# A change to a kernel

A Trainium2 kernel in raw Bass. Each change is traced through the code before it is run; then its result is given, and at the end why.

## The inputs

From the reference program:

~~~python
kernel_name = 'mk_flamingo_gated_d1_seqx_r4_5d6da5'
~~~

The reference program's inputs, by name, type and shape:

~~~text
x: float32 [4, 1024, 256]
ctx_1024: float32 [4, 154, 256]
g_xattn: float32 [1]
g_ffn: float32 [1]
L0_xattn_Wk: float32 [256, 256]
L0_xattn_Wv: float32 [256, 256]
L0_xattn_Wq: float32 [256, 256]
L0_xattn_Wo: float32 [256, 256]
L0_xattn_p_params: float32 [16, 9]
L0_ffn_gate_w: float32 [8, 256]
L0_ffn_correction_bias: float32 [8]
L0_ffn_Wg: float32 [8, 256, 128]
L0_ffn_Wu: float32 [8, 256, 128]
L0_ffn_Wd: float32 [8, 128, 256]
L0_ffn_Wg_s: float32 [256, 128]
L0_ffn_Wu_s: float32 [256, 128]
L0_ffn_Wd_s: float32 [128, 256]
~~~

## The kernel

This version passes the check below. Parts that the changes do not touch are left out, as marked.

~~~python
from contextlib import ExitStack
import concourse.bass as bass
import numpy as np
from concourse import mybir
F32 = mybir.dt.float32
F32R = mybir.dt.float32r
ALU = mybir.AluOpType
ACT = mybir.ActivationFunctionType
AX_X = mybir.AxisListType.X
P = 128
B, S, D = 4, 1024, 256
KL = 154
K1 = KL - P
KPAD = 160
H, HD = 16, 16
DIST = 4
E, I = 8, 128
NT = S // P
C = D // P
HALF = 512
NSTK = H // 2
PAIR = 2 * KL
SW = PAIR + 2 * DIST
NG = H // 4
SCALE = HD ** -0.5
EPS = 1e-5
NEG = -1e30
NE1 = E + 1
ROUTE_SCALE = 2.5
CONST = {}
# ... lines 31 to 36 left out
NKEPT = CONST["ident"][0]
NCONST = _at
# ... lines 39 to 41 left out
    def put(name, value):
        lo, hi = CONST[name]
        c[:, lo:hi] = value
# ... lines 45 to 64 left out
def attention(nc, outer, ctx, x1, tg, t):
    def sb(name, shape, dt=F32, where=ctx):
        return where.enter_context(nc.sbuf_tensor(name, shape, dt))
    def sem(name):
        return outer.enter_context(nc.semaphore(name))
    TU = NT // 2
# ... lines 71 to 84 left out
    def con(name, p0=0, p1=P):
        lo, hi = CONST[name]
        return cst[p0:p1, lo:hi]
# ... lines 88 to 108 left out
    den_d = nc.dram_tensor("den_d", (4, NG * HALF), F32).ap()
    rden_d = nc.dram_tensor("rden_d", (4, NG * HALF), F32).ap()
    W = [ctx.enter_context(nc.psum_tensor(f"work{i}", [P, HALF], F32)) for i in range(2)]
    SM = ctx.enter_context(nc.psum_tensor("smax", [P, 2, HALF], F32))
    STP = ctx.enter_context(nc.psum_tensor("sT", [P, 2, HALF], F32))
    ST = [STP[:, i, :] for i in range(2)]
    M_START = (SM, STP)
    OT = [ctx.enter_context(nc.psum_tensor(f"oT{i}", [P, HALF], F32)) for i in range(2)]
# ... lines 117 to 133 left out
    NI = 20
    NW0, NWORK = 13, 18
    X_USE, V_USE, Q_USE, K_USE, M_USE, Y_USE = (0, 11), 2, (3, 13), 5, (8, 15), (9, 16)
    K_PARTS = (range(0, 3), range(3, 6), range(6, 8))
    K_STEP, K_READ = (12, 13, 13, 14, 15, 16, 17, 17), (14, 17, 18)
    M0, NM = 3, TU * NSTK // 2
    def m_tile(h, p):
        return (0, 2, 1, 3)[p // NG] if h == 0 else TU + p // NG
    def m_stacks(p):
        s = 2 * (0, 2, 1, 3)[p % NG]
        return slice(s, s + 2)
    def body(unit, b, first=False, last=False):
        unit(b, 0, not first, not last)
        unit(b, 1, True, not last)
    def batches(eng, unit):
        body(unit, 0, first=True)
        with eng.Fori(0, B - 2) as k:
            body(unit, k + 1)
        body(unit, B - 1, last=True)
    def scores_done(eng):
        eng.wait_ge(st_ps, NI * 2 * B)
    def exp_done(eng):
        eng.wait_ge(exp_s, NI * 2 * B)
    def raw_done(eng):
        eng.wait_ge(raw_s, NG * 2 * B)
    def residual_done(eng):
        eng.wait_ge(work_free, NW0 + NWORK * B + Y_USE[0] + 2)
# ... lines 161 to 171 left out
        def q_stack(h, part):
            n = slice(h * HALF, (h + 1) * HALF)
            for r, src in enumerate((qh, ql, qh)):
                for i in (2 * part, 2 * part + 1):
                    sp.dma_start(qs[32 * r:32 * r + 32, i::4, n].bitcast(F32),
                                 src[32 * i:32 * i + 32, :, :].bitcast(F32)).then_inc(qs_in[h][part], 16)
        def k_stack(g):
            sp.dma_start(ks[0:96, 2 * g:2 * g + 2, :].bitcast(F32), km[:, 2 * g:2 * g + 2, 0:PAIR].bitcast(F32))\
                .then_inc(ks_in[g], 16)
        def m_stack(b, h):
            q0 = HALF // 2 if h == 0 else 0
            sp.wait_ge(mT_s, 2 * b + h + 1)
            sp.dma_start(qs[96:128, :, h * HALF + q0:(h + 1) * HALF].bitcast(F32),
                         mt[:, q0:HALF].unsqueeze(1).broadcast_to([32, NSTK, HALF - q0]).bitcast(F32)).then_inc(ms_in, 16)
# ... lines 186 to 250 left out
        def rstd_of(u):
            pool.wait_ge(mv_s, TU * (u + 1))
            nc.gpsimd.tensor_tensor(veps[:], mv[:, :, 1], con("eps"), ALU.add).then_inc(veps_s, 1)
            pool.wait_ge(veps_s, u + 1)
            nc.gpsimd.tensor_tensor(rstd[:], veps[:], con("mhalf"), ALU.pow).then_inc(rstd_s, 1)
        def short_chunk(b):
            pool.wait_ge(kl_s, 2 * (b + 1))
            pool.nop().then_inc(waited, 1)
            for par in range(2):
                src = km[:, par::2, 0:PAIR].rearrange("p s (j k) -> p s j k", j=2)[:, :, :, P:KL]
                dst = k2[0:96, par::2, :].rearrange("p s (q k) -> p s q k", q=4)[:, :, 2 * par:2 * par + 2, 0:K1]
                nc.gpsimd.tensor_copy(dst, src).then_inc(k2_s, 1)
        def values(use):
            pool.wait_ge(work_free, use + 1)
            pool.nop().then_inc(waited, 1)
            nc.gpsimd.tensor_copy(va[:, :, 0:HD], vs[:, 0:D].rearrange("p (h d) -> p h d", h=H)).then_inc(v_s, 1)
            strip = con("strip").unsqueeze(1).unsqueeze(3).broadcast_to([P, NG, 4, HD])
            nc.gpsimd.tensor_tensor(vb[:, :, :, 0:HD], strip,
                                    vs[:, D:D + 64].rearrange("p (g d) -> p g d", g=NG).unsqueeze(2)
                                    .broadcast_to([P, NG, 4, HD]), ALU.mult).then_inc(v_s, 1)
# ... lines 271 to 299 left out
        def unit(b, h, carry, ahead):
            u = 2 * b + h
            if ahead:
                rstd_of(u + 2)
            if carry and h == 0:
                pool.wait_ge(pv_ps, NG * u)
                values(NW0 + NWORK * (b - 1) + V_USE)
            if h == 1 and ahead:
                near(b + 1, False)
                pool.wait_ge(st_ps, NI * (u + 1))
                short_chunk(b + 1)
# ... lines 311 to 316 left out
    def scalar(act):
# ... lines 318 to 321 left out
        def constants_late():
            nc.scalar.copy(cmask[:], raw[:, 1, P:2 * P]).then_inc(const_set, 1)
            act.wait_ge(rel_set, 3)
            for r, src in enumerate((relh, relh, rell)):
                nc.scalar.copy(km[32 * r:32 * r + 32, :, PAIR:SW],
                               src[0:32, :, :].rearrange("p j d -> p (j d)").unsqueeze(1)
                               .broadcast_to([32, NSTK, 2 * DIST])).then_inc(const_set, 1)
        def selectors():
            act.wait_ge(pool_set, 4)
            for par in range(2):
                nc.scalar.copy(k2[96:128, par::2, :].rearrange("p s (q k) -> p s q k", q=4)[:, :, 2 * par:2 * par + 2, 0:K1],
                               con("head", 96, 128).rearrange("p (s j) -> p s j", j=2)[:, par::2, :].unsqueeze(3)
                               .broadcast_to([32, NG, 2, K1])).then_inc(const_set, 1)
            nc.scalar.copy(ks[96:128, :, :].rearrange("p s (j k) -> p s j k", j=2),
                           con("head", 96, 128).rearrange("p (s j) -> p s j", j=2).unsqueeze(3)
                           .broadcast_to([32, NSTK, 2, KL])).then_inc(const_set, 1)
        def x_hi(u, use):
            for c in range(C):
                act.wait_ge(xT_ps, 2 * u + c + 1)
                nc.scalar.copy(xth[:, c, :], W[(use + c) % 2][:]).then_inc(xT_hi, 1)
        def k_hi(b, start):
            act.wait_ge(kp_s, 3 * (b + 1))
            if not start:
                act.wait_ge(sm_ps, 2 * NM * b)
                act.wait_ge(k2_s, 2 * b)
                for g in range(NG):
                    act.wait_ge(ks_in[g], 16 * b)
            for j in range(2):
                nc.scalar.mul(km[:, :, j * KL:(j + 1) * KL], kp, con("odd", 0, 96)[:, j:j + 1]).then_inc(kh_s, 1)
        def q_out(u, use, chunks=range(C)):
            for c in chunks:
                act.wait_ge(q_ps, 2 * u + c + 1)
                nc.scalar.copy(qh[:, c, :], W[(use + c) % 2][:]).then_inc(q_hi, 1)
        def near(b, p, bank=SM):
            act.wait_ge(sm_ps, 2 * NM * b + p + 1)
            nc.scalar.copy(sx[:, m_tile(0, p), m_stacks(p), :], bank[:, :, 0:SW]).then_inc(sx_s, 1)
        def raw_out(u, g, start=False):
            act.wait_ge(pv_ps, NG * u + g + 1)
            if not start:
                act.wait_ge(at_s, 2 * (u - 1) + g % 2 + 1)
            nc.scalar.copy(raw[:, g, :], OT[g % 2][:]).then_inc(raw_s, 1)
        def unit(b, h, carry, ahead):
            u = 2 * b + h
            for i in range(NI):
# ... lines 366 to 373 left out
                if i == 6 and ahead:
                    x_hi(u + 2, NW0 + X_USE[h])
                if i == 11 and ahead:
                    for part in range(2):
# ... lines 378 to 387 left out
                if ahead and h == 0 and i == 19:
                    k_hi(b + 1, False)
        x_hi(0, 0)
        q_out(0, 2)
        constants_late()
        k_hi(0, True)
        x_hi(1, 8)
        selectors()
        for part in range(2):
# ... lines 397 to 403 left out
    def vector(dve):
# ... lines 405 to 409 left out
        def norm_stats(b, h):
            u = 2 * b + h
            for i in range(TU):
                nc.vector.bn_stats(stats[:, i, :], x1[:, b * NT + TU * h + i, :]).then_inc(stat_s, 1)
            dve.wait_ge(stat_s, TU * (u + 1))
            dve.nop().then_inc(waited, 1)
            for i in range(TU):
                nc.vector.bn_aggr(mv[:, i, :], stats[:, i, :]).then_inc(mv_s, 1)
        def normalised(b, h, start=False):
            u = 2 * b + h
            dve.wait_ge(rstd_s, u + 1)
            if not start:
                dve.wait_ge(xT_ps, 2 * u)
            for i in range(TU):
                nc.vector.tensor_scalar(xn[:, i, :], x1[:, b * NT + TU * h + i, :], mv[:, i, 0:1], rstd[:, i:i + 1],
                                        ALU.subtract, ALU.mult).then_inc(xn_s, 1)
        def x_lo(u, use):
            for c in range(C):
                dve.wait_ge(xT_hi, 2 * u + c + 1)
                nc.vector.tensor_tensor(xtl[:, c, :], W[(use + c) % 2][:], xth[:, c, :], ALU.subtract)\
                    .then_inc(work_free, 1)
        def q_lo(u, use, chunks=range(C)):
            for c in chunks:
                dve.wait_ge(q_hi, 2 * u + c + 1)
                nc.vector.tensor_tensor(ql[:, c, :], W[(use + c) % 2][:], qh[:, c, :], ALU.subtract)\
                    .then_inc(work_free, 1)
        def k_in(b, use, part):
            stk = K_PARTS[part]
            dve.wait_ge(k_ps, 3 * b + part + 1)
            nc.vector.tensor_scalar(kp[:, stk.start:stk.stop, :],
                                    W[use % 2][0:96, 0:len(stk) * KL].rearrange("p (s k) -> p s k", s=len(stk)),
                                    rel[0:96, 2 * DIST:], None, ALU.add).then_inc(kp_s, 1)
            dve.wait_ge(kp_s, 3 * b + part + 1)
            nc.vector.nop().then_inc(work_free, 1)
        def v_in(b, use, start):
            dve.wait_ge(v_ps, b + 1)
            if not start:
                dve.wait_ge(v_s, 2 * b)
            nc.vector.tensor_copy(vs[:], W[use % 2][:, 0:D + 64]).then_inc(work_free, 1)
        def k_lo(b):
            for j in range(2):
                lo = km[64:96, :, j * KL:(j + 1) * KL]
                dve.wait_ge(kh_s, 2 * b + j + 1)
                nc.vector.scalar_tensor_tensor(lo, kp[64:96, :, :], con("odd", 64, 96)[:, j:j + 1], lo,
                                               ALU.mult, ALU.subtract).then_inc(kl_s, 1)
        def maximum(b, h, p, bank=SM):
            dve.wait_ge(sm_ps, NM * (2 * b + h) + p + 1)
            stk = m_stacks(p)
            nc.vector.reduce_max(mx[:, m_tile(h, p), 2 * stk.start:2 * stk.stop].rearrange("p (s j) -> p s j", s=2),
                                 bank[:, :, 0:PAIR].rearrange("p s (j k) -> p s j k", j=2), AX_X).then_inc(mx_s, 1)
        def by_stack(ap):
            return ap.rearrange("p (s j) k -> p s j k", j=2)
        def over(ap, n):
            return ap.rearrange("p (s j) -> p s j", j=2).unsqueeze(3).broadcast_to([P, NSTK, 2, n])
        def tile0(b, part):
            keys = sx[:, 0, :, 0:PAIR].rearrange("p s (j k) -> p s j k", j=2)[:, :, :, 0:P]
            if part == 0:
                dve.wait_ge(d_s, 3 * b + 1)
                nc.vector.tensor_tensor(keys, keys, by_stack(d0[:]), ALU.add).then_inc(sadd_s, 1)
            elif part == 1:
                dve.wait_ge(sadd_s, 4 * b + 1)
                nc.vector.reduce_max(mx[:, 0, :], keys, AX_X).then_inc(sadd_s, 1)
            else:
                dve.wait_ge(sadd_s, 4 * b + 2)
                nc.vector.tensor_tensor(keys, keys, over(mx[:, 0, :], P), ALU.subtract).then_inc(sub_s, 1)
# ... lines 475 to 489 left out
        def minus_max(b, h, start=False):
            r = slice(2 if h == 0 else TU, TU * (h + 1))
            dve.wait_ge(mx_s, 24 * b + (8 if h == 0 else 24))
            if not start:
                dve.wait_ge(mT_ps, 2 * b + h)
            nc.vector.tensor_scalar(nm[:, r, 0:H].bitcast(F32R), mx[:, r, :], -1.0, None, ALU.mult).then_inc(nmh_s, 1)
            dve.wait_ge(nmh_s, 2 * b + h + 1)
            nc.vector.scalar_tensor_tensor(nm[:, r, H:2 * H], mx[:, r, :], -1.0, nm[:, r, 0:H],
                                           ALU.mult, ALU.subtract).then_inc(nm_s, 1)
        def max_out(b, h, use, start=False):
            u = 2 * b + h
            q0 = HALF // 2 if h == 0 else 0
            dve.wait_ge(mT_ps, u + 1)
            if not start:
                dve.wait_ge(ms_in, 16 * u)
            nc.vector.tensor_copy(mt[:, q0:HALF], W[use % 2][0:32, q0:HALF]).then_inc(mT_s, 1)
            dve.wait_ge(mT_s, u + 1)
            nc.vector.nop().then_inc(work_free, 1)
        def reciprocals(u):
            dve.wait_ge(den_in, 16 * (u + 1))
            nc.vector.reciprocal(dent[:], dent[:]).then_inc(rden_s, 1)
        def divide(u, groups=range(2)):
            dve.wait_ge(rden_in, 128 * (u + 1))
            dve.wait_ge(shift_in, 64 * (u + 1))
            for g in groups:
                nc.vector.tensor_tensor(at[:, g, :], raw[:, g, :], at[:, g, :], ALU.mult).then_inc(at_s, 1)
        def residual(b, h, pr, use):
            dve.wait_ge(y_ps, 2 * (2 * b + h) + pr + 1)
            tile = b * NT + TU * h + 2 * pr
            xs = x1[:, bass.ds(tile, 2), :]
            nc.vector.scalar_tensor_tensor(xs, W[use % 2][:].rearrange("p (t d) -> p t d", t=2), tg[:, 0:1], xs,
                                           ALU.mult, ALU.add).then_inc(work_free, 1)
        def unused(n, b, use):
            dve.wait_ge(work_free, NW0 + NWORK * b + use)
            dve.sem_inc(work_free, n)
        def unit(b, h, carry, ahead):
# ... lines 526 to 528 left out
            for i in range(NI):
# ... lines 530 to 536 left out
                if i == 6 and ahead:
                    x_lo(u + 2, NW0 + X_USE[h])
                if i in K_READ and ahead and h == 0:
                    part = K_READ.index(i)
# ... lines 541 to 586 left out
        normalised(0, 0, start=True)
        x_lo(0, 0)
        norm_stats(0, 1)
        q_lo(0, 2)
# ... lines 591 to 594 left out
        k_lo(0)
        x_lo(1, 8)
        q_lo(1, 10)
        for p in range(NM):
# ... lines 599 to 611 left out
        def last_residual():
            unused(Y_USE[0], B, 0)
            for pr in range(2):
                residual(B - 1, 1, pr, NW0 + Y_USE[0] + pr)
        return lambda: reciprocals(2 * B - 1), lambda: divide(2 * B - 1), last_residual
    def tensor(pe):
# ... lines 618 to 621 left out
        def work(b, use):
            pe.wait_ge(work_free, NW0 + NWORK * b + use - 1)
            return W[(NW0 + use) % 2]
        START = NWORK - NW0
        def transposes(u, b, use, chunks=range(C)):
            for c in chunks:
                if not (isinstance(u, int) and u == 0):
                    pe.wait_ge(work_free, NW0 + NWORK * b + use + c - 1)
                w = W[(NW0 + use + c) % 2]
                pe.wait_ge(xn_s, TU * (u + 1))
                for j in range(TU):
                    last_one = nc.tensor.transpose(w[:, j * P:(j + 1) * P], xn[:, j, c * P:(c + 1) * P], ident)
                last_one.then_inc(xT_ps, 1)
        def keys(b, use_b, use, stacks=range(NSTK)):
            for s in stacks:
                part, k = s // 3, s % 3
                if k == 0:
                    pe.wait_ge(c_in, 16 * (b + 1))
                    pe.wait_ge(work_free, NW0 + NWORK * use_b + use + part - 1)
                for c in range(C):
                    last_one = nc.tensor.matmul(W[(NW0 + use + part) % 2][0:96, k * KL:(k + 1) * KL], wk[:, c, s, :],
                                                ctxb[:, c, 0:KL], start=(c == 0), stop=(c == C - 1))
                if s + 1 == K_PARTS[part].stop:
                    last_one.then_inc(k_ps, 1)
# ... lines 646 to 661 left out
        def queries(use_b, x_use, use, pieces=range(4)):
            for m, c in (divmod(piece, C) for piece in pieces):
                if c == 0:
                    pe.wait_ge(work_free, NW0 + NWORK * use_b + x_use + 2)
                    pe.wait_ge(work_free, NW0 + NWORK * use_b + use + m - 1)
                w = W[(NW0 + use + m) % 2]
                for k, (wa, xa) in enumerate(((wql, xth), (wqh, xtl), (wqh, xth))):
                    last_one = nc.tensor.matmul(w[:], wa[:, c, m * P:(m + 1) * P], xa[:, c, :],
                                                start=(c == 0 and k == 0), stop=(c == C - 1 and k == 2))
                if c == C - 1:
                    last_one.then_inc(q_ps, 1)
# ... lines 673 to 691 left out
        def pair_scores(tile, p, bank):
            width = SW if tile < 2 else PAIR
            stk = m_stacks(p)
            for k, s in enumerate(range(stk.start, stk.stop)):
                last_one = nc.tensor.matmul(bank[:, k, 0:width], qs[0:96, s, tile * P:(tile + 1) * P], km[:, s, 0:width],
                                            start=True, stop=True)
                if tile == 0:
                    last_one = nc.tensor.matmul(bank[:, k, 0:PAIR].rearrange("p (j k) -> p j k", j=2)[:, :, 0:P], idr[:],
                                                cmask[:].unsqueeze(1).broadcast_to([P, 2, P]), start=False, stop=True,
                                                skip_group_check=True)
            last_one.then_inc(sm_ps, 1)
        def max_T(b, h, use_b, use):
            w = work(use_b, use)
            pe.wait_ge(nm_s, 2 * b + h + 1)
            for j in range(2 - 2 * h, TU):
                last_one = nc.tensor.transpose(w[0:32, j * P:(j + 1) * P], nm[:, TU * h + j, :], ident)
            last_one.then_inc(mT_ps, 1)
# ... lines 709 to 742 left out
            if i % 2 == 0:
                pe.wait_ge(exp_s, NI * u + 5 * g + 4 + short)
            if i == 0:
                if not (start and g < 2):
                    pe.wait_ge(raw_s, NG * u + g - 1)
                if h == 0 and g == 0:
                    pe.wait_ge(v_s, 2 * (b + 1))
            q0 = P if h == 0 and short else 0
            for j in (2 * (i % 2), 2 * (i % 2) + 1):
                e = ex[:, g % 2, 4 if short else j, q0:HALF]
                v = vb[:, g, j, :] if short else va[:, 4 * g + j, :]
                last_one = nc.tensor.matmul(OT[g % 2][32 * j:32 * j + 32, q0:HALF], v, e, start=not short, stop=bool(short))
            if i == 3:
                last_one.then_inc(pv_ps, 1)
        def project(b, h, pr, use_b, use):
            pe.wait_ge(at_s, 2 * (2 * b + h + 1))
            w = work(use_b, use)
            for k in range(2):
                j = 2 * pr + k
                for g in range(2):
                    last_one = nc.tensor.matmul(w[:, k * D:(k + 1) * D], at[:, g, j * P:(j + 1) * P], wo[:, g, :],
                                                start=(g == 0), stop=(g == 1))
            last_one.then_inc(y_ps, 1)
        def unit(b, h, carry, ahead):
            u = 2 * b + h
            start = h == 0 and not carry
            for i in range(NI):
                score(b, h, i, start)
                if i in (1, 2, 3, 4) and carry:
                    values(b - 1 + h, 1 - h, NG - 1, i - 1)
                if i > 5 and i % 5 > 0:
                    values(b, h, i // 5 - 1, i % 5 - 1, start)
                if 0 <= i - M0 < NM and (h == 0 or ahead):
                    max_scores(b + h, 1 - h, i - M0)
                if i in (5, 6) and ahead:
                    transposes(u + 2, b, X_USE[h], (i - 5,))
                if i in (7, 8) and ahead and h == 0:
                    values_in(b + 1, b, V_USE, ((0, 1), (2, 3, 4))[i - 7])
                if i in (9, 10, 11, 12) and ahead:
                    queries(b, X_USE[h], Q_USE[h], (i - 9,))
                if ahead and h == 0:
                    keys(b + 1, b, K_USE, [s for s in range(NSTK) if K_STEP[s] == i])
                if i == 19:
                    if h == 0 or ahead:
                        max_T(b + h, 1 - h, b, M_USE[h])
                    if carry:
                        for pr in range(2):
                            project(b - 1 + h, 1 - h, pr, b, Y_USE[h] + pr)
        transposes(0, -1, START)
        queries(-1, START, START + 2)
        keys(0, -1, START + 4)
        values_in(0, -1, START + 7)
        transposes(1, -1, START + 8)
        queries(-1, START + 8, START + 10)
        pe.wait_ge(pool_set, 5)
        pe.wait_ge(const_set, 5)
        for p in range(NM):
            if p in (0, 2):
                pe.wait_ge(qs_in[0][p // 2], 16 * 6)
            if p == 0:
                pe.wait_ge(kl_s, 2)
            if 2 <= p < 6:
                pe.wait_ge(sx_s, p - 1)
            elif 6 <= p < 10:
                pe.wait_ge(mx_s, p - 5)
            elif 10 <= p < 14:
                pe.wait_ge(sx_s, p - 5)
            elif p >= 14:
                pe.wait_ge(mx_s, p - 9)
            pair_scores(m_tile(0, p), p, M_START[p % 2])
        max_T(0, 0, -1, START + 12)
        pe.wait_ge(const_set, 8)
        batches(pe, unit)
        for i in range(4):
            values(B - 1, 1, NG - 1, i)
        def finish():
            for pr in range(2):
                project(B - 1, 1, pr, B, Y_USE[0] + pr)
        return finish
    return sync, gpsimd, scalar, vector, tensor, scores_done, exp_done, raw_done, residual_done
def experts(nc, ctx, x1, tg, t, out, attend):
    (attend_sync, attend_gpsimd, attend_scalar, attend_vector, attend_tensor, scores_done, exp_done, raw_done,
     residual_done) = attend
    def sb(name, shape, dt=F32):
        return ctx.enter_context(nc.sbuf_tensor(name, shape, dt))
    def sem(name):
        return ctx.enter_context(nc.semaphore(name))
    TB = HALF // P
    NBLK = B * S // HALF
    NR = 2 * E + 1
    XW = 2 * C * I + D
    wx = sb("wx", [P, NE1, XW])
    cst = sb("cst2", [P, NCONST])
    def con(name, p0=0, p1=P):
        lo, hi = CONST[name]
        return cst[p0:p1, lo:hi]
    bias = sb("bias", [P, E])
    gw = sb("gw", [P, C, E])
    gwh, gwl = sb("gwh", [P, C, E], F32R), sb("gwl", [P, C, E], F32R)
    gst = sb("gst", [P, C, P], F32R)
    wxh, wxl = sb("wxh", [P, NE1, XW], F32R), sb("wxl", [P, NE1, XW], F32R)
    selr = sb("selr", [NR, NE1, P], F32R)
    stats, mv = sb("stats2", [P, TB, 6]), sb("mv2", [P, TB, 2])
    veps, rstd = sb("veps2", [P, TB]), sb("rstd2", [P, TB])
    xn = sb("xn2", [P, TB, D])
    xh, xl = sb("x2h", [P, 2, C, HALF], F32R), sb("x2l", [P, 2, C, HALF], F32R)
    lgT = sb("lgT", [2 * E, HALF])
    sc = sb("sc", [P, TB, E])
    scc = sb("scc", [P, TB, E])
    gs = sb("gs", [P, TB, E // 2])
    g_gt, g_eq = sb("g_gt", [P, TB, 4, 4]), sb("g_eq", [P, TB, 4, 4])
    rank_g, rank_e = sb("rank_g", [P, TB, 4]), sb("rank_e", [P, TB, E])
    vch = sb("vch", [P, TB, E])
    e_gt, e_eq = sb("e_gt", [P, TB, E, E]), sb("e_eq", [P, TB, E, E])
    wsel = sb("wsel", [P, TB, E])
    winv = sb("winv", [P, TB])
    cw = sb("cw", [P, TB, E])
    cwc = sb("cwc", [P, TB, NR])
    cwt = sb("cwt", [NR, 2, HALF], F32R)
    R = 3
    sg = sb("sg", [P, R, HALF])
    hh, hl = sb("hh", [P, R, HALF], F32R), sb("hl", [P, R, HALF], F32R)
    def bank(name):
        return ctx.enter_context(nc.psum_tensor(name, [P, HALF], F32))
    PY = [bank("py0"), bank("py1")]
    PG = [bank("pg0"), bank("pg1")]
    PM, PC = bank("pm"), bank("pc")
    PU = [bank("pu0"), bank("pu1")]
    w_in, c_in = [sem(f"wx_in{e}") for e in range(NE1)], sem("const_in")
    w_hi, w_lo, gst_s, tab_s = sem("wx_hi"), sem("wx_lo"), sem("router_set"), sem("tables_set")
    stat_s, mv_s, veps_s, rstd_s, xn_s = sem("stat_b"), sem("mv_b"), sem("veps_b"), sem("rstd_b"), sem("xn_b")
    t_ps, t_hi, misc_free = sem("xT_ps_b"), sem("xT_hi_b"), sem("misc_free")
    gl_ps, lgT_s, lg_ps, sc_s = sem("router_ps"), sem("router_out"), sem("logits_ps"), sem("scores_set")
    route, ct_ps = sem("route_step"), sem("cwT_ps")
    sg_s, gu_ps, gu_free, cb_ps, h_done = sem("silu_set"), sem("gate_up_ps"), sem("gate_up_free"), sem("cw_ps"), sem("hidden_done")
    waited = sem("waited_b")
    hh_s, hl_done, hid_free = sem("hidden_hi"), sem("hidden_lo_done"), sem("hidden_free")
    fin_s, out_s, y_ps = sem("fin"), sem("out_stored"), sem("y_ps_b")
    block = ctx.enter_context(nc.Block())
    RG = 2
    PER = 2 * NE1
    NROUTE = 20
    LAST = NBLK // 2 - 1
    def turns(eng, item):
        item(0, 0, False)
        item(0, 1, False)
        with eng.Fori(0, LAST) as k:
            for i in range(2, PER + 2):
                item(k, i, False)
        for i in range(2, PER):
            item(LAST, i, True)
    def place(k, i, last):
        return 2 * k + i // NE1, i % NE1, not (last and i >= NE1)
    @block.sync
    def _(sp):
        def load_weights():
            for dst, src in ((cst[:], t["cst"]), (bias[:], t["bias"]), (gw[:], t["gw"])):
                sp.dma_start(dst, src).then_inc(c_in, 16)
            for e in range(NE1):
                sp.dma_start(wx[:, e, :], t["wx"][:, e, :]).then_inc(w_in[e], 16)
        attend_sync(sp, load_weights)
        with sp.Fori(0, NBLK) as n:
            sp.wait_ge(fin_s, 2 * (n + 1))
            sp.nop().then_inc(waited, 1)
            sp.dma_start(out[n], x1[:, bass.ds(n * TB, TB), :]).then_inc(out_s, 16)
        sp.wait_ge(out_s, 16 * NBLK)
    @block.gpsimd
    def _(pool):
        attend_gpsimd(pool)
        scores_done(pool)
        nc.gpsimd.memset(gst[:].bitcast(F32), 0.0).then_inc(gst_s, 1)
        nc.gpsimd.memset(cwc[:], 1.0).then_inc(gst_s, 1)
        pool.sem_inc(hl_done, R)
        pool.wait_ge(c_in, 3 * 16)
        def rstd_of(n):
            pool.wait_ge(mv_s, TB * (n + 1))
            nc.gpsimd.tensor_tensor(veps[:], mv[:, :, 1], con("eps"), ALU.add).then_inc(veps_s, 1)
            pool.wait_ge(veps_s, n + 1)
            nc.gpsimd.tensor_tensor(rstd[:], veps[:], con("mhalf"), ALU.pow).then_inc(rstd_s, 1)
        def hidden_lo(k, i):
            m = PER * k + i
            pool.wait_ge(hh_s, m + 1)
            pool.wait_ge(hid_free, m + 1)
            nc.gpsimd.tensor_tensor(hl[:, i % R, :], sg[:, i % R, :], hh[:, i % R, :], ALU.subtract).then_inc(hl_done, 1)
        def item(k, i, last):
            n, e, ahead = place(k, i, last)
            hidden_lo(k, i)
            if ahead and e == 0:
                rstd_of(n + 1)
        rstd_of(0)
        turns(pool, item)
    @block.scalar
    def _(act):
        attend_scalar(act)
        scores_done(act)
        act.sem_inc(misc_free, 1)
        act.wait_ge(c_in, 3 * 16)
        nc.scalar.copy(gwh[:], gw[:]).then_inc(tab_s, 1)
        nc.scalar.copy(selr[:], cst[0:NR, CONST["expert"][0]:CONST["expert"][1]].unsqueeze(2)
                       .broadcast_to([NR, NE1, P])).then_inc(tab_s, 1)
        def x_hi(n, slot):
            if not (isinstance(n, int) and n == 0):
                act.wait_ge(gu_ps, 1 + NE1 * (n - 1))
            for c in range(C):
                act.wait_ge(t_ps, 2 * n + c + 1)
                nc.scalar.copy(xh[:, slot, c, :], PM[:]).then_inc(t_hi, 1)
        def scores(n):
            act.wait_ge(lg_ps, n + 1)
            act.wait_ge(route, NROUTE * n)
            nc.scalar.activation(sc[:], PM[:, 0:TB * E].rearrange("p (t e) -> p t e", t=TB), ACT.Sigmoid)\
                .then_inc(sc_s, 1)
        def silu(k, i):
            m = PER * k + i
            act.wait_ge(gu_ps, 1 + m + 1)
            act.wait_ge(hl_done, m + 1)
            nc.scalar.activation(sg[:, i % R, :], PG[i % RG][:], ACT.Silu).then_inc(sg_s, 1)
        def hidden_hi(k, i):
            m = PER * k + i
            act.wait_ge(h_done, m + R + 1)
            act.wait_ge(hid_free, m + 1)
            nc.scalar.copy(hh[:, i % R, :], sg[:, i % R, :]).then_inc(hh_s, 1)
        def item(k, i, last):
            n, e, ahead = place(k, i, last)
            if not (last and i == PER - 1):
                silu(k, i + 1)
            hidden_hi(k, i)
            if ahead and e == 2:
                x_hi(n + 1, (i // NE1 + 1) % 2)
            if ahead and e == 4:
                scores(n + 1)
        for e in range(NE1):
            if e == 1:
                x_hi(0, 0)
            act.wait_ge(w_in[e], 16)
            nc.scalar.copy(wxh[:, e, :], wx[:, e, :]).then_inc(w_hi, 1)
            if e == 4:
                scores(0)
        silu(0, 0)
        turns(act, item)
    @block.vector
    def _(dve):
        attend_reciprocals, attend_divide, attend_residual = attend_vector(dve)
        scores_done(dve)
        dve.sem_inc(gu_free, RG)
        dve.sem_inc(h_done, R)
        dve.wait_ge(c_in, 3 * 16)
        dve.wait_ge(tab_s, 1)
        nc.vector.tensor_tensor(gwl[:], gw[:], gwh[:], ALU.subtract).then_inc(tab_s, 1)
        dve.wait_ge(tab_s, 3)
        dve.wait_ge(gst_s, 2)
        nc.vector.tensor_copy(gst[:, :, 0:E], gwh[:].bitcast(F32))
        nc.vector.tensor_copy(gst[:, :, E:2 * E], gwl[:].bitcast(F32)).then_inc(gst_s, 1)
        def norm_stats(n):
            for i in range(TB):
                nc.vector.bn_stats(stats[:, i, :], x1[:, n * TB + i, :]).then_inc(stat_s, 1)
            dve.wait_ge(stat_s, TB * (n + 1))
            dve.nop().then_inc(waited, 1)
            for i in range(TB):
                nc.vector.bn_aggr(mv[:, i, :], stats[:, i, :]).then_inc(mv_s, 1)
        def normalised(n):
            dve.wait_ge(rstd_s, n + 1)
            dve.wait_ge(t_ps, 2 * n)
            for i in range(TB):
                nc.vector.tensor_scalar(xn[:, i, :], x1[:, n * TB + i, :], mv[:, i, 0:1], rstd[:, i:i + 1],
                                        ALU.subtract, ALU.mult).then_inc(xn_s, 1)
        def x_lo(n, slot):
            for c in range(C):
                dve.wait_ge(t_hi, 2 * n + c + 1)
                nc.vector.tensor_tensor(xl[:, slot, c, :], PM[:], xh[:, slot, c, :], ALU.subtract).then_inc(misc_free, 1)
        def router_out(n):
            dve.wait_ge(gl_ps, n + 1)
            dve.wait_ge(lg_ps, n)
            nc.vector.tensor_copy(lgT[:], PM[0:2 * E, :]).then_inc(misc_free, 1)
        def routing(n, part):
            at = [0 if part == 0 else 8]
            def step(ins):
                ins.then_inc(route, 1)
                at[0] += 1
                dve.wait_ge(route, NROUTE * n + at[0])
            def along(ap, axis, shape):
                return ap.unsqueeze(axis).broadcast_to(shape)
            def lower(k):
                return con(f"lower{k}").rearrange("p (a b) -> p a b", a=k).unsqueeze(1).broadcast_to([P, TB, k, k])
            tt = nc.vector.tensor_tensor
            if part == 0:
                dve.wait_ge(sc_s, n + 1)
                step(tt(scc[:], sc[:], bias[:].unsqueeze(1).broadcast_to([P, TB, E]), ALU.add))
                step(tt(gs[:], scc[:, :, 0::2], scc[:, :, 1::2], ALU.add))
                sh = [P, TB, 4, 4]
                step(tt(g_gt[:], along(gs[:], 2, sh), along(gs[:], 3, sh), ALU.is_gt))
                step(tt(g_eq[:], along(gs[:], 2, sh), along(gs[:], 3, sh), ALU.is_equal))
                step(tt(g_eq[:], g_eq[:], lower(4), ALU.mult))
                step(tt(g_gt[:], g_gt[:], g_eq[:], ALU.add))
                step(nc.vector.reduce_sum(rank_g[:], g_gt[:], AX_X))
                step(nc.vector.scalar_tensor_tensor(
                    vch[:].rearrange("p t (g j) -> p t g j", j=2), along(rank_g[:], 3, [P, TB, 4, 2]), 2.0,
                    scc[:].rearrange("p t (g j) -> p t g j", j=2), ALU.is_lt, ALU.mult))
            else:
                sh = [P, TB, E, E]
                step(tt(e_gt[:], along(vch[:], 2, sh), along(vch[:], 3, sh), ALU.is_gt))
                step(tt(e_eq[:], along(vch[:], 2, sh), along(vch[:], 3, sh), ALU.is_equal))
                step(tt(e_eq[:], e_eq[:], lower(E), ALU.mult))
                step(tt(e_gt[:], e_gt[:], e_eq[:], ALU.add))
                step(nc.vector.reduce_sum(rank_e[:], e_gt[:], AX_X))
                step(nc.vector.scalar_tensor_tensor(wsel[:], rank_e[:], 4.0, sc[:], ALU.is_lt, ALU.mult))
                step(nc.vector.reduce_sum(winv[:], wsel[:], AX_X))
                step(nc.vector.tensor_scalar(winv[:], winv[:], 1e-20, 1.0 / ROUTE_SCALE, ALU.add, ALU.mult))
                step(nc.vector.reciprocal(winv[:], winv[:]))
                step(tt(cw[:], wsel[:], along(winv[:], 2, [P, TB, E]), ALU.mult))
                dve.wait_ge(ct_ps, n)
                step(nc.vector.tensor_scalar(cwc[:, :, 0:E].bitcast(F32R), cw[:], 1.0, None, ALU.mult))
                step(tt(cwc[:, :, E:2 * E], cw[:], cwc[:, :, 0:E], ALU.subtract))
        def weights_in(n, slot):
            dve.wait_ge(ct_ps, n + 1)
            if not (isinstance(n, int) and n == 0):
                dve.wait_ge(cb_ps, 1 + NE1 * (n - 1))
            nc.vector.tensor_copy(cwt[:, slot, :], PM[0:NR, :]).then_inc(misc_free, 1)
        def product(k, i):
            m = PER * k + i
            dve.wait_ge(sg_s, m + 1)
            nc.vector.tensor_tensor(sg[:, i % R, :], PU[i % RG][:], sg[:, i % R, :], ALU.mult).then_inc(gu_free, 1)
            dve.wait_ge(gu_free, m + RG + 1)
            dve.wait_ge(cb_ps, 1 + m + 1)
            dve.wait_ge(hl_done, m + 1)
            nc.vector.tensor_tensor(sg[:, i % R, :], PC[:], sg[:, i % R, :], ALU.mult).then_inc(h_done, 1)
        def residual(n):
            for pr in range(2):
                if pr == 0:
                    dve.wait_ge(y_ps, n + 1)
                else:
                    dve.wait_ge(hid_free, NE1 * (n + 1) + R)
                xs = x1[:, bass.ds(n * TB + 2 * pr, 2), :]
                nc.vector.scalar_tensor_tensor(xs, PY[pr][:].rearrange("p (t d) -> p t d", t=2), tg[:, 1:2], xs,
                                               ALU.mult, ALU.add).then_inc(fin_s, 1)
        def item(k, i, last):
            n, e, ahead = place(k, i, last)
            slot = (i // NE1 + 1) % 2
            product(k, i)
            if e == 1 and i >= NE1:
                residual(n - 1)
            if ahead and e == 0:
                norm_stats(n + 1)
            if ahead and e == 1:
                normalised(n + 1)
            if ahead and e == 2:
                x_lo(n + 1, slot)
            if ahead and e == 3:
                router_out(n + 1)
            if ahead and e == 4:
                routing(n + 1, 0)
            if ahead and e == 5:
                routing(n + 1, 1)
            if ahead and e == 6:
                weights_in(n + 1, slot)
        norm_stats(0)
        normalised(0)
        attend_reciprocals()
        for e in range(NE1):
            dve.wait_ge(w_hi, e + 1)
            nc.vector.tensor_tensor(wxl[:, e, :], wx[:, e, :], wxh[:, e, :], ALU.subtract).then_inc(w_lo, 1)
            if e == 0:
                x_lo(0, 0)
            if e == 2:
                router_out(0)
            if e == 3:
                routing(0, 0)
                routing(0, 1)
                attend_divide()
            if e == 4:
                weights_in(0, 0)
            if e == 5:
                attend_residual()
        turns(dve, item)
        residual(NBLK - 1)
    @block.tensor
    def _(pe):
        attend_finish = attend_tensor(pe)
        exp_done(pe)
        pe.sem_inc(hid_free, R)
        pe.sem_inc(gu_ps, 1)
        pe.sem_inc(cb_ps, 1)
        pe.wait_ge(tab_s, 3)
        ident = con("ident")
        pe.wait_ge(gst_s, 3)
        def split3(a, b):
            return ((a[0], b[1]), (a[1], b[0]), (a[0], b[0]))
        def transposes(n):
            for c in range(C):
                pe.wait_ge(misc_free, 4 * n + c + 1)
                if c == 0:
                    pe.wait_ge(xn_s, TB * (n + 1))
                for j in range(TB):
                    last = nc.tensor.transpose(PM[:, j * P:(j + 1) * P], xn[:, j, c * P:(c + 1) * P], ident)
                last.then_inc(t_ps, 1)
        def router(n, slot):
            pe.wait_ge(misc_free, 4 * n + 3)
            for c in range(C):
                for k, xa in enumerate((xl, xh)):
                    last = nc.tensor.matmul(PM[:], gst[:, c, :], xa[:, slot, c, :], start=(c == 0 and k == 0),
                                            stop=(c == C - 1 and k == 1))
            last.then_inc(gl_ps, 1)
        def logits(n):
            pe.wait_ge(misc_free, 4 * n + 4)
            for j in range(TB):
                last = nc.tensor.matmul(PM[:, j * E:(j + 1) * E], lgT[:, j * P:(j + 1) * P],
                                        con("expert", 0, 2 * E)[:, 0:E], start=True, stop=True)
            last.then_inc(lg_ps, 1)
        def weights_T(n):
            pe.wait_ge(sc_s, n + 1)
            pe.wait_ge(route, NROUTE * (n + 1))
            for j in range(TB):
                last = nc.tensor.transpose(PM[0:NR, j * P:(j + 1) * P], cwc[:, j, :], ident)
            last.then_inc(ct_ps, 1)
        def gate_up(k, i):
            m = PER * k + i
            u, e = divmod(i % PER, NE1)
            pe.wait_ge(gu_free, m + 1)
            pe.wait_ge(w_lo, e + 1)
            for o, out_ in ((0, PG[i % RG]), (C * I, PU[i % RG])):
                first = True
                for c in range(C):
                    w = slice(o + c * I, o + (c + 1) * I)
                    for wa, xa in split3((wxh, wxl), (xh, xl)):
                        last = nc.tensor.matmul(out_[:], wa[:, e, w], xa[:, u, c, :], start=first,
                                                stop=(c == C - 1 and wa is wxh and xa is xh))
                        first = False
            last.then_inc(gu_ps, 1)
        def weight(k, i):
            m = PER * k + i
            u, e = divmod(i % PER, NE1)
            pe.wait_ge(h_done, m + R)
            if e == 0:
                pe.wait_ge(misc_free, 4 * (2 * k + i // NE1 + 1) + 1)
            nc.tensor.matmul(PC[:], selr[:, e, :], cwt[:, u, :], start=True, stop=True).then_inc(cb_ps, 1)
        def down(k, i):
            m = PER * k + i
            n, e = 2 * k + i // NE1, i % NE1
            pe.wait_ge(hl_done, m + R + 1)
            if e == 0:
                pe.wait_ge(fin_s, 2 * n)
            for j in range(TB):
                q = slice(j * P, (j + 1) * P)
                y = PY[j // 2][:, (j % 2) * D:(j % 2 + 1) * D]
                for s, (ha, wa) in enumerate(split3((hh, hl), (wxh, wxl))):
                    last = nc.tensor.matmul(y, ha[:, i % R, q], wa[:, e, 2 * C * I:XW],
                                            start=(e == 0 and s == 0 and j % 2 == 0), stop=(e == NE1 - 1 and s == 2),
                                            skip_group_check=True)
                if j == TB - 1:
                    last.then_inc(hid_free, 1)
                elif e == NE1 - 1 and j == 1:
                    last.then_inc(y_ps, 1)
        def item(k, i, last):
            n, e, ahead = place(k, i, last)
            if not (last and i + 2 >= PER):
                gate_up(k, i + 2)
                weight(k, i + 2)
            down(k, i)
            if ahead and e == 1:
                transposes(n + 1)
            if ahead and e == 2:
                router(n + 1, (i // NE1 + 1) % 2)
            if ahead and e == 3:
                logits(n + 1)
            if ahead and e == 5:
                weights_T(n + 1)
        transposes(0)
        router(0, 0)
        logits(0)
        raw_done(pe)
        gate_up(0, 0)
        gate_up(0, 1)
        weights_T(0)
        weight(0, 0)
        attend_finish()
        weight(0, 1)
        residual_done(pe)
        turns(pe, item)
def program(nc, t, out):
    with ExitStack() as outer:
        x1 = outer.enter_context(nc.sbuf_tensor("x1", [P, B * NT, D], F32))
        tg = outer.enter_context(nc.sbuf_tensor("tg", [P, 2], F32))
        with ExitStack() as ctx:
            attend = attention(nc, outer, ctx, x1, tg, t)
        experts(nc, outer, x1, tg, t, out, attend)
def kernel(x, ctx_1024, g_xattn, g_ffn, L0_xattn_Wk, L0_xattn_Wv, L0_xattn_Wq, L0_xattn_Wo, L0_xattn_p_params,
           L0_ffn_gate_w, L0_ffn_correction_bias, L0_ffn_Wg, L0_ffn_Wu, L0_ffn_Wd, L0_ffn_Wg_s, L0_ffn_Wu_s,
           L0_ffn_Wd_s):
    from concourse import bacc
    from concourse.bass_utils import run_bass_kernel_spmd
    def rows(w):
        return w.reshape(C, P, -1).transpose(1, 0, 2)
    f = np.float32
    ctx_t = np.zeros((B, P, C, KPAD), f)
    ctx_t[..., :KL] = np.asarray(ctx_1024).transpose(0, 2, 1).reshape(B, C, P, KL).transpose(0, 2, 1, 3)
    wo = np.asarray(L0_xattn_Wo).T.reshape(2, 2, 4, HD, D)
    wx = np.zeros((P, NE1, 2 * C * I + D), f)
    for at, many, one in ((0, L0_ffn_Wg, L0_ffn_Wg_s), (C * I, L0_ffn_Wu, L0_ffn_Wu_s)):
        for e in range(NE1):
            w = np.asarray(many)[e] if e < E else np.asarray(one)
            wx[:, e, at:at + C * I] = rows(w).reshape(P, C * I)
    wx[:, :E, 2 * C * I:] = np.asarray(L0_ffn_Wd).transpose(1, 0, 2)
    wx[:, E, 2 * C * I:] = np.asarray(L0_ffn_Wd_s)
    arrays = {
        "x": np.asarray(x).reshape(B * S, D),
        "ctx": ctx_t,
        "cst": constants(),
        "rel": np.tile(np.asarray(L0_xattn_p_params), (P // HD, 1)),
        "gates": np.tile(np.concatenate([np.asarray(g_xattn), np.asarray(g_ffn)])[None], (P, 1)),
        "wq": rows(np.asarray(L0_xattn_Wq).T),
        "wk": np.tile(rows(np.asarray(L0_xattn_Wk).T).reshape(P, C, NSTK, 1, 32), (1, 1, 1, 3, 1)).reshape(P, C, NSTK, 96),
        "wv": rows(np.asarray(L0_xattn_Wv).T),
        "wo": wo.transpose(2, 0, 3, 1, 4).reshape(P, 2, D),
        "bias": np.tile(np.asarray(L0_ffn_correction_bias)[None], (P, 1)),
        "gw": rows(np.asarray(L0_ffn_gate_w).T),
        "wx": wx,
    }
    arrays = {"in_" + name: np.ascontiguousarray(a) for name, a in arrays.items()}
    nc = bacc.Bacc("TRN2", target_bir_lowering=False, num_devices=1)
    t = {name[3:]: nc.dram_tensor(name, a.shape, F32, kind="ExternalInput").ap() for name, a in arrays.items()}
    t["x"] = t["x"].rearrange("(b t p) d -> b p t d", b=B, p=P)
    out = nc.dram_tensor("out", (B * S, D), F32, kind="ExternalOutput").ap()
    program(nc, t, out.rearrange("(n t p) d -> n p t d", n=B * S // HALF, p=P))
    result = run_bass_kernel_spmd(nc, [arrays], core_ids=[0])
    return result.results[0]["out"].reshape(B, S, D)
~~~

## The check

Each version is built for the chip and then run in the instruction-level simulator with its race detector on. The run must end, and the outputs must be finite and agree with the reference within bounds. A version can fail by a data race, a semaphore race, a deadlock, NaN or inf, wrong values, a read of memory that it has not written, or a refusal by the build. The simulator fills memory that was never written with NaN and refuses most reads of bytes that still belong to an earlier tile.

## Change 1, to the kernel above

~~~diff
--- before.py
+++ after.py
@@ -940,10 +940,10 @@
         nc.scalar.copy(gwh[:], gw[:]).then_inc(tab_s, 1)
         nc.scalar.copy(selr[:], cst[0:NR, CONST["expert"][0]:CONST["expert"][1]].unsqueeze(2)
                        .broadcast_to([NR, NE1, P])).then_inc(tab_s, 1)
-        def x_hi(n, slot):
+        def x_hi(n, slot, chunks=range(C)):
             if not (isinstance(n, int) and n == 0):
                 act.wait_ge(gu_ps, 1 + NE1 * (n - 1))
-            for c in range(C):
+            for c in chunks:
                 act.wait_ge(t_ps, 2 * n + c + 1)
                 nc.scalar.copy(xh[:, slot, c, :], PM[:]).then_inc(t_hi, 1)
         def scores(n):
@@ -966,9 +966,9 @@
             if not (last and i == PER - 1):
                 silu(k, i + 1)
             hidden_hi(k, i)
-            if ahead and e == 2:
-                x_hi(n + 1, (i // NE1 + 1) % 2)
-            if ahead and e == 4:
+            if ahead and e in (2, 3):
+                x_hi(n + 1, (i // NE1 + 1) % 2, (e - 2,))
+            if ahead and e == 5:
                 scores(n + 1)
         for e in range(NE1):
             if e == 1:
@@ -1005,8 +1005,8 @@
             for i in range(TB):
                 nc.vector.tensor_scalar(xn[:, i, :], x1[:, n * TB + i, :], mv[:, i, 0:1], rstd[:, i:i + 1],
                                         ALU.subtract, ALU.mult).then_inc(xn_s, 1)
-        def x_lo(n, slot):
-            for c in range(C):
+        def x_lo(n, slot, chunks=range(C)):
+            for c in chunks:
                 dve.wait_ge(t_hi, 2 * n + c + 1)
                 nc.vector.tensor_tensor(xl[:, slot, c, :], PM[:], xh[:, slot, c, :], ALU.subtract).then_inc(misc_free, 1)
         def router_out(n):
@@ -1077,6 +1077,8 @@
         def item(k, i, last):
             n, e, ahead = place(k, i, last)
             slot = (i // NE1 + 1) % 2
+            if ahead and e == 7:
+                weights_in(n + 1, slot)
             product(k, i)
             if e == 1 and i >= NE1:
                 residual(n - 1)
@@ -1084,16 +1086,12 @@
                 norm_stats(n + 1)
             if ahead and e == 1:
                 normalised(n + 1)
-            if ahead and e == 2:
-                x_lo(n + 1, slot)
-            if ahead and e == 3:
+            if ahead and e in (2, 3):
+                x_lo(n + 1, slot, (e - 2,))
+            if ahead and e == 4:
                 router_out(n + 1)
-            if ahead and e == 4:
-                routing(n + 1, 0)
-            if ahead and e == 5:
-                routing(n + 1, 1)
-            if ahead and e == 6:
-                weights_in(n + 1, slot)
+            if ahead and e in (5, 6):
+                routing(n + 1, e - 5)
         norm_stats(0)
         normalised(0)
         attend_reciprocals()
@@ -1126,8 +1124,8 @@
         pe.wait_ge(gst_s, 3)
         def split3(a, b):
             return ((a[0], b[1]), (a[1], b[0]), (a[0], b[0]))
-        def transposes(n):
-            for c in range(C):
+        def transposes(n, chunks=range(C)):
+            for c in chunks:
                 pe.wait_ge(misc_free, 4 * n + c + 1)
                 if c == 0:
                     pe.wait_ge(xn_s, TB * (n + 1))
@@ -1197,13 +1195,13 @@
                 gate_up(k, i + 2)
                 weight(k, i + 2)
             down(k, i)
-            if ahead and e == 1:
-                transposes(n + 1)
-            if ahead and e == 2:
+            if ahead and e in (1, 2):
+                transposes(n + 1, (e - 1,))
+            if ahead and e == 3:
                 router(n + 1, (i // NE1 + 1) % 2)
-            if ahead and e == 3:
+            if ahead and e == 4:
                 logits(n + 1)
-            if ahead and e == 5:
+            if ahead and e == 6:
                 weights_T(n + 1)
         transposes(0)
         router(0, 0)
~~~

### Trace

1. The diff, hunk by hunk.
   - ACT `x_hi`: gains `chunks`; touches `xh`, PM, `t_ps`, `t_hi`, `gu_ps`.
   - ACT `item`: chunk 0 of `x_hi` at e=2, chunk 1 at e=3; `scores` moves from e=4 to e=5 (PM, `sc`, `lg_ps`, `route`, `sc_s`).
   - DVE `x_lo`: gains `chunks`; touches `xl`, PM, `t_hi`, `misc_free`.
   - DVE `item`, top: `weights_in` runs at e=7, ahead of `product` (PM, `cwt`, `ct_ps`, `cb_ps`, `misc_free`).
   - DVE `item`, rest: `x_lo` chunks at e=2 and 3, `router_out` at 4, `routing` parts at 5 and 6; `weights_in` leaves e=6.
   - PE `transposes`: gains `chunks` (PM, `xn`, `misc_free`, `xn_s`, `t_ps`).
   - PE `item`: transposes at e=1 and 2, router at 3, logits at 4, `weights_T` at 6 (was 5).

2. Semaphore bases. `h_done` is seeded with R=3 by DVE and raised once by each `product`. `gu_free` is seeded with RG=2, `cb_ps` and `gu_ps` with 1 each. PE's `item(k, i)` runs `gate_up(k, i + 2)`, then `weight(k, i + 2)`, then `down(k, i)`, and only then the per-block stage. `weight` holds at `pe.wait_ge(h_done, m + R)`, so `weight(m)` needs products 0 to m-1 complete. Inside `item(i)`, `weight(i+2)` therefore needs `product(i+1)`, which DVE reaches in its own item i+1.

3. Chunked transposes, block 1, k=0. PE item 1: `weight(3)` needs `product(2)`; then chunk 0 waits `misc_free >= 5`. Block 0 gives 1 (ACT seed) + 2 (`x_lo`) + 1 (`router_out`) + 1 (`weights_in`) = 5, so it proceeds once `xn_s >= 8`, supplied by DVE item 1. ACT item 2 runs `silu(3)`, `hidden_hi(2)`, then `x_hi` chunk 0 on `t_ps >= 3`. DVE item 2 runs `product(2)`, then `x_lo` chunk 0 on `t_hi >= 3`, raising `misc_free` to 6. PE item 2 passes `weight(4)` after `product(3)`; chunk 1 then waits for 6, which is present. Can chunk 1 overwrite PM while a reader is still in it? The DVE read raises `misc_free` on completion, and it followed the ACT read through `t_hi`, so PM is free.

4. Is `xn` protected, given that only c=0 waits on `xn_s`? Chunk 1 follows chunk 0 on the same PE queue, and `xn_s >= 8` covers all four tiles of both chunks. The next rewrite holds at `dve.wait_ge(t_ps, 2 * n)`, which counts both chunks. Each separate `x_hi` call still executes `act.wait_ge(gu_ps, 1 + NE1 * (n - 1))`, so the `xh` slot's guard survives the split. For block 1 the threshold is 1, met by the seed.

5. Router and logits. ACT item 3 needs `silu(4)` (from `gate_up(4)`, PE item 2) and `hidden_hi(3)`, then reads chunk 1 on `t_ps >= 4`; DVE item 3 raises `misc_free` to 7. PE item 3: `weight(5)` needs `product(4)`, available after DVE finishes item 3, whose `x_lo` needs only PE item 2. The router then passes `misc_free >= 7`. DVE item 4 waits `gl_ps >= 2` after `product(4)`, so nothing circles there, and raises `misc_free` to 8. PE item 4: `weight(6)` needs `product(5)`, in DVE item 5 ahead of routing; logits waits for 8.

6. Scores and routing. ACT item 5 runs `silu(6)` (from `gate_up(6)`, PE item 4), `hidden_hi(5)`, then `scores` on `lg_ps >= 2`. DVE item 5 runs `product(5)` before `dve.wait_ge(sc_s, n + 1)`. PE's logits needed only `product(5)`, already done, so routing part 0 goes forward. PE item 5's `weight(7)` needs `product(6)`, the first piece of DVE item 6. Routing part 1 in that item waits `ct_ps >= 1`, supplied by the prologue's `weights_T(0)`. The moves down to this point are ordered and live.

7. The moved `weights_in` at e=7. Question: does `weights_T` reach PE before something that needs `product(7)`?
   - DVE item 7 first runs `weights_in(n + 1, slot)`, and its first line is `dve.wait_ge(ct_ps, n + 1)`. With n+1=1 as the argument this is `ct_ps >= 2`. Only `weights_T` raises `ct_ps`: `weights_T(0)` gave 1, and `weights_T(1)` gives the second.
   - `weights_T(1)` sits at the end of PE item 6. Ahead of it on the same engine is `weight(0, 8)`, holding at `h_done >= 8 + 3 = 11`.
   - `h_done` is 3 plus completed products. After DVE item 6 the products are 0 to 6, so the value is 10. The eleventh count is `product(7)`, which stands behind `weights_in` in DVE item 7.

8. Can anything break the circle? PE's earlier `gate_up(8)` needs `gu_free >= 9` = 2 + 7, met by products 0 to 6, so PE does get to `weight(8)`. The other `h_done` increment is the one seed `dve.sem_inc(h_done, R)`, already counted. A semaphore wait stands in its engine's stream: the Trainium skill's TensorE page limits the PE reorder to pulling LDWEIGHTS ahead while matmuls stay in program order, and its PSUM page gives VectorE a strict FIFO. `weights_T` cannot overtake `weight(8)`, nor `product(7)` overtake `weights_in`. The omitted attention lines use their own semaphores and come before `turns`.

9. Did the old placement have the same circle? It had `weights_T` at PE e=5, behind `weight(7)`, which needs `product(6)`; `weights_in` came at DVE e=6 after `product(6)`. That order is open. Moving PE one item later while putting the DVE wait ahead of `product(7)` closes the circle.

10. Remaining places. `weight` with e=0 waits `misc_free >= 9` at i+2=9, PE item 7, which is never reached. The second block (i=15, 16) and later trips of the loop repeat the same pattern but lie behind the stop. No new tile, dtype or operand appears, so space and legality are unchanged.

11. Forecast: the chunked PM handoffs are ordered by `misc_free` and `t_hi`, and no race was found ahead of the stop. In the first trip, PE stands at `h_done >= 11` in item 6 while DVE stands at `ct_ps >= 2` in item 7; each needs the other on every schedule. ACT, Pool and the output DMA then starve, so the version should end in a deadlock.

Verdict before the run: it deadlocks (chance of passing: 2 in 100).

### Result

The version deadlocked.

~~~text
DeadlockException: Deadlock detected!
simulate(): machine quiescent with 31 timeline(s) still parked — deadlock:
  core 0 I-1600: parked on SemWait { wait: SyncWait { sync_type: semaphore, id: 194, ant_name: Some("hidden_done"), wait_mode: sem_ge_reg, wait_value: None, wait_reg: Some("Activation_tmp_1597") }, receive_overhead_ns: 4 }
  core 0 I-394: parked on SemWait { wait: SyncWait { sync_type: semaphore, id: 199, ant_name: Some("fin"), wait_mode: sem_ge_reg, wait_value: None, wait_reg: Some("SP_tmp_391") }, receive_overhead_ns: 0 }
  core 0 I-5363: parked on SemWait { wait: SyncWait { sync_type: semaphore, id: 194, ant_name: Some("hidden_done"), wait_mode: sem_ge_reg, wait_value: None, wait_reg: Some("PE_tmp_5360") }, receive_overhead_ns: 29 }
  core 0 I-6389: parked on SemWait { wait: SyncWait { sync_
~~~

## Trying a fix

Steps 7 and 8 found it. PE I-5363 waits on hidden_done for product(7), and DVE holds that product behind weights_in's ct_ps wait. ACT I-1600 and SP I-394 starve. The message is cut before DVE. weights_in must follow product(7) and precede product(8).

~~~diff
--- before.py
+++ after.py
@@ -1078,6 +1078,4 @@
             n, e, ahead = place(k, i, last)
             slot = (i // NE1 + 1) % 2
-            if ahead and e == 7:
-                weights_in(n + 1, slot)
             product(k, i)
             if e == 1 and i >= NE1:
@@ -1093,4 +1091,6 @@
             if ahead and e in (5, 6):
                 routing(n + 1, e - 5)
+            if ahead and e == 7:
+                weights_in(n + 1, slot)
         norm_stats(0)
         normalised(0)
~~~

product(7) now raises h_done to 11, so weight(8) and weights_T(1) run, and weights_in gets ct_ps 2. It then raises misc_free to 9 before product(8), and weight(9) needs exactly both. The second block repeats this. The cwt slot keeps its cb_ps guard and PM its misc_free order. The remaining risk is a race in the later block turns, which the stop kept hidden; every count there keeps its order, so a pass is likely. Chance of passing: 93 in 100.

The patched version passed the check.

The pass confirms, in the simulator and not on a chip, that `weights_in` after `product(7)` opens the circle. The patch cures the fault and gives up only that call's place ahead of `product`; the moved and chunked stages stay. No other printed place shows the slip. "precede product(8)" is too strict: `weight(9)` needs `product(8)` and `misc_free` of 9, and `product(9)` waits for `weight(9)` through `cb_ps`, so `weights_in` has to precede `product(9)`.

## Why change 1 failed

A wait may stand ahead of a step only if no increment that it counts comes, on another engine, after a wait for that step, whether direct or through the waits of further engines. The rule follows from in-order streams. Before the change `weights_in` stood after `product` and asked nothing of a later one. By the code a chip would hang too: the Trainium skill's page on debugging hangs lists unsatisfiable semaphore waits as a cause. Not run on a chip.

The trace in hindsight. The forecast was right. Steps 7 and 8 decided it and hold on a recount: 3 + 7 = 10 falls short of 11, and `gu_free >= 9` is met. So do `misc_free` at 5, 6, 7 and 8 in steps 3 to 5. The parked waits on `hidden_done` and `fin` agree with step 11. The printed message breaks off in the line of I-6389, before it shows an engine or a semaphore, so DVE's wait on `ct_ps` is read from the code. The pass of the patched version shows that the chunked PM handoffs and the shifted stages, which it keeps, are sound in the simulator, as steps 3 to 6 held. Step 8's remark that the omitted attention lines use their own semaphores is an inference about lines that are not printed.

To carry over. When a stage is moved later on one engine, or its consumer's wait is moved ahead of another step on a second engine, count the semaphore that step raises against every wait standing before the stage on the first engine.
